# Gate projection of the first attention block split into two 64-row contraction halves that run side by side on the PE array

A Trainium2 kernel in raw Bass, reviewed for correctness before it was run.

## The reference

~~~python
import numpy as np
import jax
import jax.numpy as jnp
def _softmax(x, axis=-1):
    return jax.nn.softmax(x, axis=axis)
def _gelu(x):
    return jax.nn.gelu(x, approximate=True)
def _silu(x):
    return jax.nn.silu(x)
def _sigmoid(x):
    return jax.nn.sigmoid(x)
def _layernorm(x, axis=-1, eps=1e-05):
    m = jnp.mean(x, axis=axis, keepdims=True)
    v = jnp.var(x, axis=axis, keepdims=True)
    return (x - m) / jnp.sqrt(v + eps)
def _scatter_add(tgt, idx, src, axis=0):
    return tgt.at[idx].add(src)
def _segment_sum(src, seg, n):
    return jax.ops.segment_sum(src, seg, n)
kernel_name = 'mk_hybrid_d1_jaxref_r8_b0eea7'
def setup_inputs(seed: int=0):
    np.random.seed(seed)
    _w = jnp.asarray
    def _L0_attn_a_setup():
        import jax, jax.numpy as jnp
        import numpy as np
        B, S, D = (4, 512, 128)
        GROUP = 32
        HEAD = 128
        INNER = 256
        key = jax.random.key(seed)
        ks = jax.random.split(key, 16)
        s = 0.02
        return {'x': jax.random.normal(ks[0], (B, S, D), jnp.float32), 'Wv': jax.random.normal(ks[1], (D, INNER), jnp.float32) * s, 'bv': jnp.zeros((INNER,), jnp.float32), 'Wg': jax.random.normal(ks[2], (D, INNER), jnp.float32) * s, 'bg': jnp.zeros((INNER,), jnp.float32), 'Win': jax.random.normal(ks[3], (D, HEAD), jnp.float32) * s, 'bin_': jnp.zeros((HEAD,), jnp.float32), 'Wout': jax.random.normal(ks[4], (INNER, D), jnp.float32) * s, 'bout': jnp.zeros((D,), jnp.float32), 'g_qq': 1.0 + jax.random.normal(ks[5], (HEAD,), jnp.float32) * s, 'b_qq': jnp.zeros((HEAD,), jnp.float32), 'g_qk': 1.0 + jax.random.normal(ks[6], (HEAD,), jnp.float32) * s, 'b_qk': jnp.zeros((HEAD,), jnp.float32), 'g_lq': 1.0 + jax.random.normal(ks[7], (HEAD,), jnp.float32) * s, 'b_lq': jnp.zeros((HEAD,), jnp.float32), 'g_lk': 1.0 + jax.random.normal(ks[8], (HEAD,), jnp.float32) * s, 'b_lk': jnp.zeros((HEAD,), jnp.float32)}
    _L0_attn_a_in = _L0_attn_a_setup()
    def _L0_attn_b_setup():
        import jax, jax.numpy as jnp
        import numpy as np
        B, S, D = (2, 256, 128)
        H, P = (16, 64)
        NUM_OUT = 128
        key = jax.random.key(seed)
        ks = jax.random.split(key, 9)
        sc = 0.05
        return {'x': jax.random.normal(ks[0], (B, S, D), jnp.float32), 'q_w': jax.random.normal(ks[1], (H, P, D), jnp.float32) * sc, 'q_b': jax.random.normal(ks[2], (H, 1, P), jnp.float32) * sc, 'k_w': jax.random.normal(ks[3], (H, P, D), jnp.float32) * sc, 'k_b': jax.random.normal(ks[4], (H, 1, P), jnp.float32) * sc, 'v_w': jax.random.normal(ks[5], (H, P, D), jnp.float32) * sc, 'v_b': jax.random.normal(ks[6], (H, 1, P), jnp.float32) * sc, 'l_w': jax.random.normal(ks[7], (NUM_OUT, P * H), jnp.float32) * sc, 'l_b': jax.random.normal(ks[8], (1, NUM_OUT), jnp.float32) * sc}
    _L0_attn_b_in = _L0_attn_b_setup()
    def _L0_ffn_setup():
        import jax, jax.numpy as jnp
        import numpy as np
        K = 2
        CAP_FACTOR = 1.25
        key = jax.random.key(seed)
        ks = jax.random.split(key, 6)
        B, T, C, H, E = (8, 256, 128, 512, 8)
        return {'x': jax.random.normal(ks[0], (B, T, C), dtype=jnp.float32), 'Wr': jax.random.normal(ks[1], (C, E), dtype=jnp.float32) * 0.02, 'W1': jax.random.normal(ks[2], (E, C, H), dtype=jnp.float32) * 0.02, 'b1': jax.random.normal(ks[3], (E, H), dtype=jnp.float32) * 0.02, 'W2': jax.random.normal(ks[4], (E, H, C), dtype=jnp.float32) * 0.02, 'b2': jax.random.normal(ks[5], (E, C), dtype=jnp.float32) * 0.02}
    _L0_ffn_in = _L0_ffn_setup()
    _d = {'L0_attn_a_x': _L0_attn_a_in['x'], 'L0_attn_a_Wv': _L0_attn_a_in['Wv'], 'L0_attn_a_bv': _L0_attn_a_in['bv'], 'L0_attn_a_Wg': _L0_attn_a_in['Wg'], 'L0_attn_a_bg': _L0_attn_a_in['bg'], 'L0_attn_a_Win': _L0_attn_a_in['Win'], 'L0_attn_a_bin_': _L0_attn_a_in['bin_'], 'L0_attn_a_Wout': _L0_attn_a_in['Wout'], 'L0_attn_a_bout': _L0_attn_a_in['bout'], 'L0_attn_a_g_qq': _L0_attn_a_in['g_qq'], 'L0_attn_a_b_qq': _L0_attn_a_in['b_qq'], 'L0_attn_a_g_qk': _L0_attn_a_in['g_qk'], 'L0_attn_a_b_qk': _L0_attn_a_in['b_qk'], 'L0_attn_a_g_lq': _L0_attn_a_in['g_lq'], 'L0_attn_a_b_lq': _L0_attn_a_in['b_lq'], 'L0_attn_a_g_lk': _L0_attn_a_in['g_lk'], 'L0_attn_a_b_lk': _L0_attn_a_in['b_lk'], 'L0_attn_b_q_w': _L0_attn_b_in['q_w'], 'L0_attn_b_q_b': _L0_attn_b_in['q_b'], 'L0_attn_b_k_w': _L0_attn_b_in['k_w'], 'L0_attn_b_k_b': _L0_attn_b_in['k_b'], 'L0_attn_b_v_w': _L0_attn_b_in['v_w'], 'L0_attn_b_v_b': _L0_attn_b_in['v_b'], 'L0_attn_b_l_w': _L0_attn_b_in['l_w'], 'L0_attn_b_l_b': _L0_attn_b_in['l_b'], 'L0_ffn_Wr': _L0_ffn_in['Wr'], 'L0_ffn_W1': _L0_ffn_in['W1'], 'L0_ffn_b1': _L0_ffn_in['b1'], 'L0_ffn_W2': _L0_ffn_in['W2'], 'L0_ffn_b2': _L0_ffn_in['b2']}
    _x0 = _d['L0_attn_a_x']
    _d['L0_attn_a_x'] = jax.random.normal(jax.random.fold_in(jax.random.key(seed), 1), (4, 1024, 128), dtype=_x0.dtype)
    del _x0
    return _d
def reference(L0_attn_a_x, L0_attn_a_Wv, L0_attn_a_bv, L0_attn_a_Wg, L0_attn_a_bg, L0_attn_a_Win, L0_attn_a_bin_, L0_attn_a_Wout, L0_attn_a_bout, L0_attn_a_g_qq, L0_attn_a_b_qq, L0_attn_a_g_qk, L0_attn_a_b_qk, L0_attn_a_g_lq, L0_attn_a_b_lq, L0_attn_a_g_lk, L0_attn_a_b_lk, L0_attn_b_q_w, L0_attn_b_q_b, L0_attn_b_k_w, L0_attn_b_k_b, L0_attn_b_v_w, L0_attn_b_v_b, L0_attn_b_l_w, L0_attn_b_l_b, L0_ffn_Wr, L0_ffn_W1, L0_ffn_b1, L0_ffn_W2, L0_ffn_b2):
    def _L0_attn_a_ref(x, Wv, bv, Wg, bg, Win, bin_, Wout, bout, g_qq, b_qq, g_qk, b_qk, g_lq, b_lq, g_lk, b_lk):
        import jax, jax.numpy as jnp
        import numpy as np
        B, S, D = (4, 512, 128)
        GROUP = 32
        HEAD = 128
        INNER = 256
        b, s, d = x.shape
        g = s // GROUP
        xc = x.reshape(b, g, GROUP, d)
        v = jax.nn.silu(xc @ Wv + bv)
        gate = jax.nn.silu(xc @ Wg + bg)
        x_ = jax.nn.silu(xc @ Win + bin_)
        quad_q = x_ * g_qq + b_qq
        quad_k = x_ * g_qk + b_qk
        lin_q = x_ * g_lq + b_lq
        lin_k = x_ * g_lk + b_lk
        scale = jnp.asarray(INNER ** 0.5, x.dtype)
        attn = jnp.einsum('bgns,bgms->bgnm', quad_q, quad_k) / scale
        causal_mask = jnp.triu(jnp.ones((GROUP, GROUP), bool), 1)
        attn = jnp.where(causal_mask, 0.0, attn)
        attn = jnp.square(jax.nn.relu(attn))
        v_quad = jnp.einsum('bgnm,bgme->bgne', attn, v)
        kv = jnp.einsum('bgcs,bgce->bgse', lin_k, v)
        kv = jnp.cumsum(kv, axis=1) - kv
        v_lin = jnp.einsum('bgcs,bgse->bgce', lin_q, kv)
        o = (v_quad + v_lin) * gate
        o = o @ Wout + bout
        return o.reshape(b, s, d)
    def _L0_attn_b_ref(x, q_w, q_b, k_w, k_b, v_w, v_b, l_w, l_b):
        import jax, jax.numpy as jnp
        import numpy as np
        B, S, D = (2, 256, 128)
        H, P = (16, 64)
        NUM_OUT = 128
        q = jnp.einsum('bsd,hpd->bhsp', x, q_w) + q_b
        k = jnp.einsum('bsd,hpd->bhsp', x, k_w) + k_b
        v = jnp.einsum('bsd,hpd->bhsp', x, v_w) + v_b
        scores = jnp.einsum('bhqp,bhkp->bhqk', q, k) / jnp.sqrt(jnp.float32(P))
        attn = jax.nn.softmax(scores, axis=2)
        ctx = jnp.einsum('bhqk,bhkp->bqhp', attn, v)
        concat = ctx.reshape(ctx.shape[0], ctx.shape[1], H * P)
        out = concat @ l_w.T + l_b
        return out
    def _L0_ffn_ref(x, Wr, W1, b1, W2, b2):
        import jax, jax.numpy as jnp
        import numpy as np
        K = 2
        CAP_FACTOR = 1.25
        B, T, C = x.shape
        E = Wr.shape[1]
        capacity = int(T / E * CAP_FACTOR)
        probs = jax.nn.softmax(x @ Wr, axis=-1)
        topk_probs, topk_experts = jax.lax.top_k(probs, K)
        S = T * K
        e_flat = topk_experts.reshape(B, S)
        p_flat = topk_probs.reshape(B, S)
        x_rep = jnp.repeat(x, K, axis=1)
        onehot = jax.nn.one_hot(e_flat, E, dtype=jnp.int32)
        pos_all = jnp.cumsum(onehot, axis=1) - onehot
        pos = jnp.take_along_axis(pos_all, e_flat[..., None], axis=-1)[..., 0]
        keep = pos < capacity
        pos_c = jnp.minimum(pos, capacity - 1)
        b_idx = jnp.broadcast_to(jnp.arange(B)[:, None], (B, S))
        buf = jnp.zeros((E, B, capacity, C), dtype=x.dtype)
        buf = buf.at[e_flat, b_idx, pos_c].add(x_rep * keep[..., None].astype(x.dtype))
        h = jax.nn.relu(jnp.einsum('ebnc,ech->ebnh', buf, W1) + b1[:, None, None, :])
        y = jnp.einsum('ebnh,ehc->ebnc', h, W2) + b2[:, None, None, :]
        y_tok = y[e_flat, b_idx, pos_c]
        y_tok = y_tok * keep[..., None].astype(x.dtype) * p_flat[..., None]
        out = y_tok.reshape(B, T, K, C).sum(axis=2)
        return out
    x = L0_attn_a_x
    x = x + _L0_attn_a_ref(_layernorm(x, axis=-1), L0_attn_a_Wv, L0_attn_a_bv, L0_attn_a_Wg, L0_attn_a_bg, L0_attn_a_Win, L0_attn_a_bin_, L0_attn_a_Wout, L0_attn_a_bout, L0_attn_a_g_qq, L0_attn_a_b_qq, L0_attn_a_g_qk, L0_attn_a_b_qk, L0_attn_a_g_lq, L0_attn_a_b_lq, L0_attn_a_g_lk, L0_attn_a_b_lk)
    x = x + _L0_ffn_ref(_layernorm(x, axis=-1), L0_ffn_Wr, L0_ffn_W1, L0_ffn_b1, L0_ffn_W2, L0_ffn_b2)
    x = x + _L0_attn_b_ref(_layernorm(x, axis=-1), L0_attn_b_q_w, L0_attn_b_q_b, L0_attn_b_k_w, L0_attn_b_k_b, L0_attn_b_v_w, L0_attn_b_v_b, L0_attn_b_l_w, L0_attn_b_l_b)
    x = x + _L0_ffn_ref(_layernorm(x, axis=-1), L0_ffn_Wr, L0_ffn_W1, L0_ffn_b1, L0_ffn_W2, L0_ffn_b2)
    return x
_drawn_inputs = setup_inputs
def setup_inputs(seed=0):
    import zlib
    import numpy as np
    out = dict(_drawn_inputs(seed))
    spreads = {'L0_attn_a_bv': (0.0, 0.1),
     'L0_attn_a_bg': (0.0, 0.1),
     'L0_attn_a_bin_': (0.0, 0.1),
     'L0_attn_a_bout': (0.0, 0.1),
     'L0_attn_a_b_qq': (0.0, 0.1),
     'L0_attn_a_b_qk': (0.0, 0.1),
     'L0_attn_a_b_lq': (0.0, 0.1),
     'L0_attn_a_b_lk': (0.0, 0.1)}
    factors = {}
    for name, (base, spread) in spreads.items():
        noise = np.random.default_rng([zlib.crc32(name.encode()), seed]).standard_normal(out[name].shape)
        drawn = base * np.exp(spread * noise) if base else spread * noise
        out[name] = jnp.asarray(drawn.astype(out[name].dtype))
    for name, factor in factors.items():
        out[name] = (out[name] * factor).astype(out[name].dtype)
    return out
~~~

## The kernel before

This version passed the check below.

Parts that the change does not touch are left out, as marked.

~~~python
from contextlib import ExitStack
import concourse.bass as bass
from concourse import mybir
F32 = mybir.dt.float32
F32R = mybir.dt.float32r
BF16 = mybir.dt.bfloat16
U32 = mybir.dt.uint32
I32 = mybir.dt.int32
ALU = mybir.AluOpType
ACT = mybir.ActivationFunctionType
X_AXIS = mybir.AxisListType.X
P = 128
B = 4
S = 1024
T = S // P
HALF = 512
GROUP = 32
INNER = 256
EH = INNER // P
E = 8
CAP = int(S / E * 1.25)
HID = 512
HC = HID // P
SLOTS = E * CAP
ST = SLOTS // P
HEADS = 16
HD = 64
PAIRS = HEADS // 2
EPS = 1e-5
NEWTON = 3
SKIPPED = float(4 * B * SLOTS)
WQ, WQ2, WK, WV = 0, P, 2 * P, 3 * P
def bass_hybrid(nc, x, wv, bv, wg, win, wout, bout, cols_a, wr, w1, b1, w2, b2, wqkv, bqk, bvv, wl, bl, out):
    with ExitStack() as keep:
        def sb(name, shape, dt=F32, stack=keep):
            return stack.enter_context(nc.sbuf_tensor(name, shape, dt))
        def sem(name):
            return keep.enter_context(nc.semaphore(name))
        bank = keep.enter_context(nc.psum_tensor("bank", [P, 8, HALF], F32))
        xres = sb("xres", [P, B * T, P])
        xhat = sb("xhat", [P, T, P])
        xhat_r = sb("xhat_r", [P, T, P])
        xT = sb("xT", [P, S])
        xT_r = sb("xT_r", [P, S])
        ident = sb("ident", [P, P])
        stats = sb("stats", [P, B * T, 6])
        meanvar = sb("meanvar", [P, B * T, 2])
        rstd = sb("rstd", [P, B * T])
        half_var = sb("half_var", [P, B * T])
        varp = sb("varp", [P, B * T])
        newton = sb("newton", [P, B * T])
        shift = sb("shift", [P, B * T])
        magic = sb("magic", [P, B * T], I32)
        warm = sb("warm", [P, 1])
        warmed = sem("warmed")
        w1_sb = sb("w1_sb", [P, E, HID])
        w2_sb = sb("w2_sb", [P, E, HC, P])
        b1_sb = sb("b1_sb", [P, E * HC])
        b2_sb = sb("b2_sb", [P, E])
        wr_sb = sb("wr_sb", [P, E])
        before = sb("before", [P, P], BF16)
        ones = sb("ones", [P, P], BF16)
        rev = sb("rev", [P, E])
        rowbase = sb("rowbase", [P, B, E])
        slot_no = sb("slot_no", [P, CAP])
        bl_sb = sb("bl_sb", [P, P])
        bout_sb = sb("bout_sb", [P, P])
        wl_sb = sb("wl_sb", [P, PAIRS, P])
        bqk_sb = sb("bqk_sb", [P, PAIRS, 3])
        bvv_sb = sb("bvv_sb", [P, PAIRS, P])
        wqkv_sb = sb("wqkv_sb", [P, PAIRS, 4 * P])
        xslots = nc.dram_tensor("xslots", [B * SLOTS, P], F32, kind="Internal").ap()
        owners = nc.dram_tensor("owners", [B * SLOTS, 2], F32, kind="Internal").ap()
        yslots = nc.dram_tensor("yslots", [B * SLOTS, P], F32, kind="Internal").ap()
        load_x0 = [sem("load_x00"), sem("load_x01")]
        load_x = sem("load_x")
        load_a = sem("load_a")
        load_w = sem("load_w")
        load_f = sem("load_f")
        load_r = sem("load_r")
        load_c = sem("load_c")
        a_split = sem("a_split")
        c_bias = sem("c_bias")
        consts = sem("consts")
        magic_set = sem("magic_set")
        pool_step = sem("pool_step")
        dve_step = sem("dve_step")
        zeroed = sem("zeroed")
        la_xhat, la_tr, la_xT, la_hi, la_lo = (sem(n) for n in ("la_xhat", "la_tr", "la_xT", "la_hi", "la_lo"))
        lf_xhat, lf_tr, lf_xT = (sem(n) for n in ("lf_xhat", "lf_tr", "lf_xT"))
        la_rstd, lf_rstd = sem("la_rstd"), sem("lf_rstd")
        a_bias, a_lq = sem("a_bias"), sem("a_lq")
        a_xproj, a_gproj, a_vproj, a_lktr = sem("a_xproj"), sem("a_gproj"), sem("a_vproj"), sem("a_lktr")
        a_sq, a_sl, a_kv, a_o, a_out = sem("a_sq"), sem("a_sl"), sem("a_kv"), sem("a_o"), sem("a_out")
        a_xs, a_gs, a_v, a_lkt, a_usq = sem("a_xs"), sem("a_gs"), sem("a_v"), sem("a_lkt"), sem("a_usq")
        a_feat, a_vbias, a_u, a_at = sem("a_feat"), sem("a_vbias"), sem("a_u"), sem("a_at")
        a_state, a_gated, a_res = sem("a_state"), sem("a_gated"), sem("a_res")
        f_lg, f_pos, f_str, f_h, f_y, f_ytr = (sem(n) for n in ("f_lg", "f_pos", "f_str", "f_h", "f_y", "f_ytr"))
        f_sub, f_exp, f_m, f_idx = sem("f_sub"), sem("f_exp"), sem("f_m"), sem("f_idx")
        f_kept = sem("f_kept")
        f_plc = sem("f_plc")
        f_xs, f_ha, f_ya, f_ys = (sem(n) for n in ("f_xs", "f_ha", "f_ya", "f_ys"))
        f_sc, f_ld, f_st, f_comb = (sem(n) for n in ("f_sc", "f_ld", "f_st", "f_comb"))
        f_ga = [sem("f_ga0"), sem("f_ga1")]
        f_gq = [sem(f"f_gq{q}") for q in range(4)]
        f_gb = [sem("f_gb0"), sem("f_gb1")]
        c_dup = [sem("c_dup0"), sem("c_dup1")]
        c_first, c_second = ([sem(f"{n}{h}") for h in range(2)] for n in ("c_first", "c_second"))
        c_proj, c_hi, c_pev = (sem(n) for n in ("c_proj", "c_hi", "c_pev"))
        c_low, c_high, c_phalf, g_half = sem("c_low"), sem("c_high"), sem("c_phalf"), sem("g_half")
        c_qk, c_max, c_exp, c_vs, c_av = (sem(n) for n in ("c_qk", "c_max", "c_exp", "c_vs", "c_av"))
        c_ctx = [sem("c_ctx0"), sem("c_ctx1")]
        c_out, c_res = sem("c_out"), sem("c_res")
        m_xhat, m_tr, m_xT = (sem(n) for n in ("m_xhat", "m_tr", "m_xT"))
        g_full, g_free, g_xhat, g_exp, g_chosen, g_idx = (sem(n) for n in ("g_full", "g_free", "g_xhat", "g_exp", "g_chosen", "g_idx"))
        g_sc, g_ld, g_st, g_comb = (sem(n) for n in ("g_sc", "g_ld", "g_st", "g_comb"))
        g_ga = [sem("g_ga0"), sem("g_ga1")]
        g_late = sem("g_late")
        la_warm, la_half = sem("la_warm"), sem("la_half")
        t_hi, t_lo, t_oh = sem("t_hi"), sem("t_lo"), sem("t_oh")
        t_own, t_ld, t_w, t_sum, t_res = (sem(n) for n in ("t_own", "t_ld", "t_w", "t_sum", "t_res"))
        t_rows, t_ahi, t_alo = sem("t_rows"), sem("t_ahi"), sem("t_alo")
        stored = sem("stored")
        waits = sem("waits")
        def hold(engine, s, value):
            engine.wait_ge(s, value)
            engine.sem_inc(waits, 1)
        class Steps:
            def __init__(self, engine, s):
                self.engine, self.sem, self.n = engine, s, 0
            def wait(self):
                self.engine.wait_ge(self.sem, self.n)
            def done(self, ins):
                self.n = self.n + 1
                ins.then_inc(self.sem, 1)
            def then(self, ins):
                self.done(ins)
                self.wait()
        per_row = {
            a_xproj: 2, a_gproj: 4, a_vproj: 4, a_lktr: 2, a_sq: 2, a_sl: 2, a_kv: 4, a_o: 4, a_out: 2,
            a_xs: 2, a_gs: 4, a_v: 4, a_lkt: 2, a_usq: 2, a_feat: 3, a_lq: 1, a_vbias: 4, a_u: 2, a_at: 2, a_state: T - 1,
            a_gated: 4, a_res: 2,
            f_lg: 1, f_pos: 1, f_str: 3, f_h: E, f_y: E, f_ytr: 3, f_sub: 1, f_exp: 1, f_m: 1, f_idx: 1,
            f_xs: 3, f_ha: E, f_ya: E, f_ys: 3, f_ld: 16, f_st: 16, f_comb: 2 * T,
        }
        LN_ROUTE, LN_MAIN, LN_NEXT, LN_BESIDE = 0, 5, 2, 4
        N_ROUTE, N_MAIN = T, [3 * T, 3 * T, 0, 2 * T]
        def shift_vector(v, step, c0, done, n=T):
            c = slice(c0, c0 + n)
            step.wait()
            nc.vector.scalar_tensor_tensor(out=shift[:, c], in0=meanvar[:, c, 0], scalar=-1.0, in1=rstd[:, c],
                                           op0=ALU.mult, op1=ALU.mult).then_inc(done, 1)
        def a_stats_vector(v, step, row):
            stats_vector(v, step, N_MAIN[row], row, range(T))
            aggr_vector(v, step, N_MAIN[row])
        RSTD_PIECES = 3 + 3 * NEWTON
        def rstd_piece(v, step, c0, n, i):
            c = slice(c0, c0 + n)
            y, z = rstd[:, c], newton[:, c]
            step.wait()
            if i == 0:
                step.done(nc.vector.tensor_scalar(varp[:, c], meanvar[:, c, 1], EPS, None, ALU.add))
            elif i == 1:
# ... lines 164 to 224 left out
        def xT_scalar(a, row, bk):
            for h in range(2):
                c = slice(h * HALF, (h + 1) * HALF)
                a.wait_ge(la_tr, 2 * row + h + 1)
                nc.scalar.activation(xT[:, c], bank[:, bk + h, :], ACT.Copy).then_inc(la_xT, 1)
                a.wait_ge(la_xT, 2 * row + h + 1)
                nc.scalar.activation(xT_hi[:, c], xT[:, c], ACT.Copy).then_inc(la_hi, 1)
        def xT_lo_vector(v, row):
            for h in range(2):
                c = slice(h * HALF, (h + 1) * HALF)
                v.wait_ge(la_hi, 2 * row + h + 1)
                nc.vector.tensor_tensor(xT_lo[:, c], xT[:, c], xT_hi[:, c].bitcast(F32), ALU.subtract).then_inc(la_lo, 1)
        def half_turned(xh, half, bk):
            for t in range(4):
# ... lines 239 to 254 left out
        def cols(i, n=P):
            return slice(i * n, (i + 1) * n)
        stage_f = keep
        def small(name, dt=F32):
# ... lines 259 to 263 left out
        halves_4, halves_2 = (sb(f"halves_{n}", [P, 2 * T, n], stack=stage_f) for n in (4, 2))
        nmax, rsum, rinv, rk = (sb(n, [P, T], stack=stage_f) for n in ("nmax", "rsum", "rinv", "rk"))
        ptop = sb("ptop", [P, 2, T], stack=stage_f)
        kept = sb("kept", [P, 2, T], stack=stage_f)
# ... lines 268 to 279 left out
        POS_A, POS_F = (5, HALF - T * E), (1, 0)
        TR = [(2, 0, 4), (3, 4, 8), (4, 8, ST)]
# ... lines 282 to 304 left out
        AHEAD = [(0, 0, 4), (1, 4, 8), (0, 8, ST)]
        TR_AHEAD = [(0, 0, 4), (1, 4, 8), (7, 8, ST)]
# ... lines 307 to 323 left out
        def experts_tensor(pe, m, beside, residual=None, turned=TR, begun=False, following=None):
# ... lines 325 to 353 left out
            beside(E)
            if following is not None:
                begin_tensor(pe, m + 1, following)
                pe.wait_ge(f_xs, 3 * (m + 2))
            pe.wait_ge(f_ya, E * (m + 1))
            for bk, lo, hi in turned if following is None else TR_AHEAD:
                for i in range(lo, hi):
                    ins = nc.tensor.transpose(bank[:, bk, cols(i - lo)], yT[:, cols(i)], ident[:])
# ... lines 362 to 386 left out
        def first_norm_scalar(a):
            def beside(e):
                if e == E:
                    for h in range(2):
                        c = slice(h * HALF, (h + 1) * HALF)
                        a.wait_ge(m_tr, h + 1)
                        nc.scalar.activation(xT[:, c], bank[:, LN_MAIN + h, :], ACT.Copy).then_inc(m_xT, 1)
# ... lines 394 to 448 left out
        def choose_vector(v, step, m):
# ... lines 450 to 456 left out
            for k in range(2):
                step.then(nc.vector.tensor_reduce(ptop[:, k, :], p_now[:], X_AXIS, ALU.max))
                step.then(nc.vector.tensor_tensor(eq[:], p_now[:], over_e(ptop[:, k, :]), ALU.is_equal))
                step.then(nc.vector.tensor_tensor(key[:], eq[:], rev[:].unsqueeze(1).to_broadcast([P, T, E]), ALU.mult))
                step.then(nc.vector.tensor_reduce(rk[:], key[:], X_AXIS, ALU.max))
                step.then(nc.vector.tensor_tensor(oh[:, k], key[:], over_e(rk[:]), ALU.is_equal))
                if k == 0:
                    step.then(nc.vector.scalar_tensor_tensor(out=pr2[:], in0=oh[:, 0], scalar=-2.0, in1=pr[:],
# ... lines 465 to 530 left out
        def scatter_in_attention(p, m, next_row=None):
# ... lines 532 to 544 left out
                scatter(p, m, [5 + k])
            for k in range(4):
                hold(p, a_o, 4 * r + k + 1)
                scatter(p, m, [7 + k])
                if k == 1 and next_row is not None:
                    bias_gpsimd(p, next_row)
            for h in range(2):
                hold(p, a_out, 2 * r + h + 1)
                scatter(p, m, [11 + h])
        def scatter_in_next(p, m):
            r = m + 3
            hold(p, a_xproj, 2 * r + 2)
            scatter(p, m, [13])
            for k in range(2):
                hold(p, a_gproj, 4 * r + 2 * k + 2)
                scatter(p, m, [14 + k])
        def beside_expert(p, i):
            hold(p, f_h, E + i + 1)
        def gather(p, step, m, b):
            hold(p, f_comb, 2 * T * m)
            step.then(nc.gpsimd.tensor_copy(row_g[:].rearrange("p k t -> p (k t)"),
                                            row_ring[:, bass.ds(b, 1), :].rearrange("p a c -> p (a c)")))
            hold(p, f_st, 16 * (m + 1))
            for q in range(4):
                for k in range(2):
                    beside_expert(p, 11 + 2 * q + k)
                    for t in (2 * q, 2 * q + 1):
                        nc.gpsimd.indirect_dma_start(out=yg[:, k, t, :], out_offset=None, in_=yslots[:, :],
                                                     in_offset=bass.IndirectOffsetOnAxis(ap=row_g[:, k, t:t + 1], axis=0),
                                                     bounds_check=B * SLOTS - 1, oob_is_err=False).then_inc(f_gq[q], 16)
        def load_slots(sp, m, b):
            hold(sp, f_st, 16 * m)
            hold(sp, f_sc, 256 * m)
            sp.dma_start(slots_sb[:], xslots[bass.ds(b * SLOTS, SLOTS), :].rearrange("(i p) c -> p i c", p=P)).then_inc(f_ld, 16)
        def store_slots(sp, m, b):
            hold(sp, f_ys, 3 * (m + 1))
            sp.dma_start(yslots[bass.ds(b * SLOTS, SLOTS), :].rearrange("(i p) c -> p i c", p=P), slots_sb[:]).then_inc(f_st, 16)
        stage_a = ExitStack()
        xhat_r1 = sb("xhat_r1", [P, T, P], stack=stage_a)
        xT_hi, xT_lo = (sb(n, [P, S], F32R, stack=stage_a) for n in ("xT_hi", "xT_lo"))
        wa_sb = sb("wa_sb", [P, P + 2 * INNER], stack=stage_a)
        wa_hi, wa_lo = (sb(n, [P, P + 2 * INNER], F32R, stack=stage_a) for n in ("wa_hi", "wa_lo"))
        WG, WVA = P, P + INNER
        wout_sb = sb("wout_sb", [P, EH, P], stack=stage_a)
        bv_sb = sb("bv_sb", [P, INNER], stack=stage_a)
        ca = sb("ca", [P, 11], stack=stage_a)
        m_quad = sb("m_quad", [P, P], stack=stage_a)
        m_lin = sb("m_lin", [P, P], stack=stage_a)
        base = sb("base", [P, S], stack=stage_a)
        qqT, qkT, lqT, lkT = (sb(n, [P, S], stack=stage_a) for n in ("qqT", "qkT", "lqT", "lkT"))
        gateT = sb("gateT", [P, EH, S], stack=stage_a)
        vact = sb("vact", [P, T, INNER], stack=stage_a)
        lk = sb("lk", [P, T, P], stack=stage_a)
        relu_m = sb("relu_m", [P, S], stack=stage_a)
        attnT = sb("attnT", [P, S], stack=stage_a)
        state = sb("state", [P, T, INNER], stack=stage_a)
        V_BANK = [6, 7, 0, 1]
        KV_BANK = [6, 6, 7, 7, 4, 4, 5]
        slots2, slots3 = (buf[:].rearrange("p t c -> p (t c)")[:, 0:SLOTS].rearrange("p (i c) -> p i c", c=P) for buf in (vact, state))
        def a_tensor(pe, row, route=None, places=None, turn=False, slots=None):
            r = row + 1
            for h in range(2):
                pe.wait_ge(la_hi, 2 * row + h + 1)
                x_hi, x_lo, o = xT_hi[:, cols(h, HALF)], xT_lo[:, cols(h, HALF)], bank[:, 1 - h, :]
                nc.tensor.matmul(o, wa_hi[:, 0:P], x_hi, start=True, stop=False)
                nc.tensor.matmul(o, wa_lo[:, 0:P], x_hi, start=False, stop=False)
                pe.wait_ge(la_lo, 2 * row + h + 1)
                nc.tensor.matmul(o, wa_hi[:, 0:P], x_lo, start=False, stop=True).then_inc(a_xproj, 1)
            def gate(e):
                c = slice(WG + e * P, WG + (e + 1) * P)
                for h in range(2):
                    x_hi, x_lo, o = xT_hi[:, cols(h, HALF)], xT_lo[:, cols(h, HALF)], bank[:, 4 - 2 * e + h, :]
                    nc.tensor.matmul(o, wa_hi[:, c], x_hi, start=True, stop=False)
                    nc.tensor.matmul(o, wa_lo[:, c], x_hi, start=False, stop=False)
                    nc.tensor.matmul(o, wa_hi[:, c], x_lo, start=False, stop=True).then_inc(a_gproj, 1)
            def values(half):
                if half == 0:
                    pe.wait_ge(a_res, 2 * r)
                else:
                    pe.wait_ge(a_xs, 2 * r + 2)
                for t in range(4 * half, 4 * half + 4):
                    x_hi, x_lo, o = xT_hi[:, cols(t)], xT_lo[:, cols(t)], bank[:, V_BANK[t // 2], cols(t % 2, INNER)]
                    nc.tensor.matmul(o, x_hi, wa_hi[:, WVA:], start=True, stop=False)
                    nc.tensor.matmul(o, x_hi, wa_lo[:, WVA:], start=False, stop=False)
                    ins = nc.tensor.matmul(o, x_lo, wa_hi[:, WVA:], start=False, stop=True)
                    if t % 2:
                        ins.then_inc(a_vproj, 1)
            gate(1)
            if places is not None:
                positions(pe, places + 1, POS_A)
            values(0)
            if places is not None:
                pe.wait_ge(f_kept, places + 1)
            gate(0)
            values(1)
            pe.wait_ge(a_gs, 4 * r + 4)
            pe.wait_ge(a_feat, 3 * r + 1)
            for t in range(T):
                ins = nc.tensor.transpose(bank[:, 4 + t // 4, cols(t % 4)], lkT[:, cols(t)], ident[:])
                if t % 4 == 3:
                    ins.then_inc(a_lktr, 1)
            pe.wait_ge(a_feat, 3 * r + 3)
            for t in range(T):
                ins = nc.tensor.matmul(bank[:, 2 + t // 4, cols(t % 4)], qkT[:, cols(t)], qqT[:, cols(t)],
                                       start=True, stop=True)
                if t % 4 == 3:
                    ins.then_inc(a_sq, 1)
            pe.wait_ge(a_lq, r + 1)
            pe.wait_ge(a_vbias, 4 * r + 4)
            for t in range(T):
                ins = nc.tensor.matmul(bank[:, t // 4, cols(t % 4)], lkT[:, cols(t)], lqT[:, cols(t)],
                                       start=True, stop=True)
                if t % 4 == 3:
                    ins.then_inc(a_sl, 1)
            pe.wait_ge(a_v, 4 * r + 4)
            pe.wait_ge(a_lkt, 2 * r + 2)
            for t in range(T - 1):
                ins = nc.tensor.matmul(bank[:, KV_BANK[t], cols(t % 2, INNER)], lk[:, t, :], vact[:, t, :],
                                       start=True, stop=True)
                if t % 2 or t == T - 2:
                    ins.then_inc(a_kv, 1)
            pe.wait_ge(a_at, 2 * r + 2)
            for e in range(EH):
                for t in range(T):
                    o = bank[:, (2 if e == 0 else 0) + t // 4, cols(t % 4)]
                    ins = nc.tensor.matmul(o, vact[:, t, cols(e)], attnT[:, cols(t)], start=True, stop=(t == 0))
                    if t > 0:
                        if e == 0:
                            pe.wait_ge(a_state, 7 * r + t)
                        ins = nc.tensor.matmul(o, state[:, t, cols(e)], lqT[:, cols(t)], start=False, stop=True)
                    if t % 4 == 3:
                        ins.then_inc(a_o, 1)
                if e == 0 and route is not None:
                    route_turn_tensor(pe, route, LN_BESIDE)
            if turn:
                pe.wait_ge(a_gated, 4 * r + 2)
                a_turn_tensor(pe, row + 1, LN_NEXT)
            if route is not None:
                pe.wait_ge(load_r, 16)
                logits_tensor(pe, route, 5)
            if slots is not None:
                pe.wait_ge(a_state, 7 * (r + 1))
                pe.wait_ge(a_gated, 4 * r + 2)
                slots_tensor(pe, slots, slots_sb, TR)
            pe.wait_ge(a_gated, 4 * r + 4)
# ... lines 690 to 695 left out
        def a_scalar(a, row, route=None, turn=False):
# ... lines 697 to 700 left out
            for n, e in enumerate((1, 0)):
                for h in range(2):
                    a.wait_ge(a_gproj, 4 * r + 2 * n + h + 1)
                    nc.scalar.activation(gateT[:, e, cols(h, HALF)], bank[:, 4 - 2 * e + h, :], ACT.Silu,
                                         bias=ca[:, e:e + 1]).then_inc(a_gs, 1)
# ... lines 706 to 714 left out
            for h in range(2):
                a.wait_ge(a_u, 2 * r + h + 1)
                nc.scalar.activation(relu_m[:, cols(h, HALF)], relu_m[:, cols(h, HALF)], ACT.Square).then_inc(a_usq, 1)
            if route is not None:
                route_norm_scalar(a, route)
            if turn:
                a_rows_scalar(a, row + 1)
            if route is not None:
                route_turn_scalar(a, route, LN_BESIDE)
            if turn:
                xT_scalar(a, row + 1, LN_NEXT)
            if route is not None:
                probs_scalar(a, route + 1)
        def a_residual_vector(v, row):
# ... lines 729 to 735 left out
        def a_vector(v, step, row, route=None, places=None):
            r = row + 1
            def beside(i):
                if route is not None:
                    route_rstd_piece(v, step, route, i)
            def second(i):
# ... lines 742 to 745 left out
            else:
                a_residual_vector(v, row - 1)
            if places is not None:
                kept_vector(v, step, places + 1, POS_A)
            if route is not None:
                stats_vector(v, step, N_ROUTE, route, range(T))
                aggr_vector(v, step, N_ROUTE)
# ... lines 753 to 806 left out
            if row == 0:
                a_stats_vector(v, step, 2)
            if route is not None:
                logits_vector(v, step, route + 1, 5)
            if row < B - 1:
                xT_lo_vector(v, row + 1)
            if route is not None:
                choose_vector(v, step, route + 1)
            if row == B - 1:
# ... lines 816 to 830 left out
        SC = [(0, 1), (2, 3)]
        CX = (4, 5)
        PJ = (6, 7)
        FIRST_PJ = (7, 6, 5, 2, 4, 5)
        STEPS = PAIRS * T
        LAST = B * STEPS - 1
        NPAIRS = B * PAIRS
        def rows(h):
            return slice(h * HD, (h + 1) * HD)
        def chunks_of(b):
            out = {13: ("xr", 0), 14: ("xr", 1), 15: ("lg", 0), 19: ("pos", 0)}
# ... lines 842 to 851 left out
        LONG = ("lg", "down")
        CHUNK = {}
# ... lines 854 to 858 left out
        def project(pe, pi, k, bk):
# ... lines 860 to 867 left out
            if k < 4:
                c = (WK, WK, WQ, WQ2)[k]
                for h in range(2):
                    ins = nc.tensor.matmul(bank[rows(h), bk, :], wqkv_sb[:, row, c + h * HD:c + (h + 1) * HD], xT_c[:, cols(k % 2, HALF)],
                                           start=True, stop=True)
            else:
                for t in range(4):
                    for h in range(2):
                        ins = nc.tensor.matmul(bank[rows(h), bk, cols(t)], xT_c[:, cols(8 * (k - 4) + 2 * t + h, HD)],
                                               wqkv_sb[:, row, WV:WV + P], start=True, stop=True)
            ins.then_inc(c_proj, 1)
# ... lines 879 to 884 left out
        def project_piece(g, r, first, t):
# ... lines 886 to 888 left out
            if k < 4:
                c = (WK, WK, WQ, WQ2)[k]
                n = HALF // 2 if split(g) else HALF
                for h in range(2):
                    ins = nc.tensor.matmul(bank[rows(h), PJ[0] + t, 0:n], wqkv_sb[rows(r), row, c + h * HD:c + (h + 1) * HD],
                                           xT_c[rows(r), k % 2 * HALF + t * n:k % 2 * HALF + (t + 1) * n], start=first, stop=not first)
                return ins
            bk, i, n = (PJ[0] + t // 2, t % 2, 2) if split(g) else (PJ[0], t, 4)
            for h in range(2):
                ins = nc.tensor.matmul(bank[rows(h), bk, cols(i)], xT_c[rows(r), cols(8 * (k - 4) + 2 * t + h, HD)],
                                       wqkv_sb[rows(r), row, WV:WV + P], start=first and i == 0, stop=not first and i == n - 1)
            return ins
        def out_piece(g, r, first, t):
            pi, k = g // T - 1, g % T - 6
            bk, i, n = (PJ[0] + t // 2, t % 2, 2) if split(g) else (PJ[0], t, 4)
            for h in range(2):
                ins = nc.tensor.matmul(bank[rows(h), bk, cols(i)], ctxT[pi % 2][rows(r), cols(8 * k + 2 * t + h, HD)],
                                       wl_sb[rows(r), pi % PAIRS, :], start=first and i == 0, stop=not first and i == n - 1)
            return ins
# ... lines 908 to 911 left out
        def out_tensor(pe, pi, n, bk):
# ... lines 913 to 915 left out
            for t in range(4):
                for h in range(2):
                    ins = nc.tensor.matmul(bank[rows(h), bk, cols(t)], ctxT[pi % 2][:, cols(8 * n + 2 * t + h, HD)], wl_sb[:, pi % PAIRS, :],
                                           start=True, stop=True)
            ins.then_inc(c_out, 1)
# ... lines 921 to 928 left out
        def qk_evac(a, pi, k, src):
# ... lines 930 to 933 left out
            dst = (kst if k < 2 else qst)[par][:, cols(k % 2, HALF)].rearrange("p (b c) -> p b c", c=HALF // 2)
            c, scale = ((2, 1.0), (2, 1.0), (0, HD ** -0.5), (1, HD ** -0.5))[k]
            nc.scalar.activation(dst, src, ACT.Identity, bias=bqk_sb[:, row, c:c + 1], scale=scale).then_inc(c_hi, 1)
        def v_evac(v, pi, k, src):
# ... lines 938 to 941 left out
        def score_part(pe, g, h, half):
# ... lines 943 to 956 left out
            for c in range(2):
                ins = nc.tensor.matmul(bank[rows(c), SC[h][n], :], kk[r, cols(2 * j + c, HD)], qst[pi % 2][r, cols(n, HALF)],
                                       start=True, stop=True)
            if half == 1:
# ... lines 961 to 997 left out
        def scale_v(v, step, g):
# ... lines 999 to 1001 left out
            if g > 1:
                v.wait_ge(c_av, g - 1)
            nc.vector.tensor_tensor(vsc[s][:].rearrange("p (h c) -> p h c", c=HD),
                                    vst[pi % 2][:, j, :].rearrange("p (h c) -> p h c", c=HD),
                                    zinv[:, 2 * s:2 * s + 2].unsqueeze(2).to_broadcast([P, 2, HD]), ALU.mult).then_inc(c_vs, 1)
        def ctx_low_vector(v, pi):
            v.wait_ge(c_av, T * (pi + 1))
# ... lines 1009 to 1051 left out
        def turned(bk, lo, hi, src, r):
            for t in range(lo, hi):
                for c in range(2):
                    ins = nc.tensor.matmul(bank[rows(c), bk, cols(2 * t + r, HD)], src(t)[rows(r), rows(c)], ident[rows(r), rows(r)],
                                           start=True, stop=True)
            return ins
        def chunk_piece(pe, g, r, first, q):
# ... lines 1059 to 1072 left out
            elif kind == "lg":
                for t in (2 * q, 2 * q + 1):
                    for h in range(2):
                        ins = nc.tensor.matmul(bank[rows(h), bk, t * E:(t + 1) * E], xT_r[rows(r), cols(2 * t + h, HD)], wr_sb[rows(r), :],
                                               start=first and t == 0, stop=not first and t == T - 1)
            elif kind == "pos":
# ... lines 1079 to 1083 left out
                for t in (range(3) if q == 0 else range(3, T - 1)):
                    for c in range(2):
                        ins = nc.tensor.matmul(pos[rows(c), t + 1:T, :], ones[rows(r), rows(c)],
                                               chosen[rows(r), t:t + 1, :].to_broadcast([HD, T - 1 - t, E]),
                                               start=False, stop=not first and t == T - 2)
            elif kind == "up":
                e = i // 2
                for h in range(2):
                    ins = nc.tensor.matmul(bank[rows(h), bk, cols(q, CAP)], w1_sb[rows(r), e, cols(4 * (i % 2) + 2 * q + h, HD)],
                                           xsT[rows(r), cols(e, CAP)], start=first and q == 0, stop=not first and q == 1)
            else:
# ... lines 1095 to 1139 left out
        def newton_vector(v, step, c0, rounds, first, n=T):
            c = slice(c0, c0 + n)
            y, z = rstd[:, c], newton[:, c]
            step.wait()
# ... lines 1144 to 1195 left out
        def f_route_vector(v, step, b, piece):
# ... lines 1197 to 1199 left out
            def best(k, p_now):
                step.then(nc.vector.tensor_reduce(ptop[:, k, :], p_now[:], X_AXIS, ALU.max))
                step.then(nc.vector.tensor_tensor(eq[:], p_now[:], over_e(ptop[:, k, :]), ALU.is_equal))
                step.then(nc.vector.tensor_tensor(key[:], eq[:], rev[:].unsqueeze(1).to_broadcast([P, T, E]), ALU.mult))
                step.then(nc.vector.tensor_reduce(rk[:], key[:], X_AXIS, ALU.max))
                step.then(nc.vector.tensor_tensor(oh[:, k], key[:], over_e(rk[:]), ALU.is_equal))
            if piece == 0:
                v.wait_ge(g_full, n_lg + 1)
# ... lines 1208 to 1263 left out
        COMBINE_AT = 36
# ... lines 1265 to 1404 left out
        def c_vector(v, step):
            v.wait_ge(load_c, 48)
            bq = bqk_sb[:, :, 0:2]
            nc.vector.tensor_scalar(bq, bq, HD ** -0.5, None, ALU.mult).then_inc(c_bias, 1)
            c_norm_vector(v, step, 0, 7)
            for h in range(2):
# ... lines 1411 to 1440 left out
        def store_third(sp, h):
            hold(sp, g_comb, 2 * T * B - 4 * (1 - h))
            r = slice((B - 2) * S + h * HALF, (B - 2) * S + (h + 1) * HALF)
            sp.dma_start(out[r, :].rearrange("(t p) c -> p t c", p=P),
                         xres[:, (B - 2) * T + 4 * h:(B - 2) * T + 4 * h + 4, :]).then_inc(stored, 16)
# ... lines 1446 to 1450 left out
        def c_sync(sp):
            first_swap(sp)
            store_slots(sp, 3, 2)
            for g in range(LAST + 1):
# ... lines 1455 to 1457 left out
                fb = (b - 1) % B
                slots = slice(fb * SLOTS, (fb + 1) * SLOTS)
                if s == 31:
                    if b == 0:
# ... lines 1462 to 1545 left out
        SPREAD = [(0, 0, 4), (1, 4, 8), (5, 8, ST)]
        def split_last(p, step):
            hold(p, lf_xhat, 2 * B)
            for h in range(2):
                t = slice(4 * h, 4 * h + 4)
                nc.gpsimd.tensor_copy(xh_hi[:, t, :], xhat_r[:, t, :]).then_inc(t_hi, 1)
                p.wait_ge(t_hi, h + 1)
# ... lines 1553 to 1597 left out
        TR_LAST = [(0, 0, 4), (1, 4, 7), (2, 7, ST)]
        ANSWERS = (3, 4, 5, 6)
# ... lines 1600 to 1657 left out
        def spread_tensor(pe, m):
            pe.wait_ge(t_lo, 2)
            for t in range(T):
                pe.wait_ge(t_oh, t + 1)
                for bk, lo, hi in SPREAD:
                    for part in (xh_hi, xh_lo):
                        ins = nc.tensor.matmul(bank[:, bk, 0:(hi - lo) * P], part[:, t, :],
                                               oh_t[t][:, lo * P:hi * P],
                                               start=(t == 0 and part is xh_hi), stop=(t == T - 1 and part is xh_lo))
                    if t == T - 1:
                        ins.then_inc(f_str, 1)
# ... lines 1669 to 1687 left out
        def _(sp):
# ... lines 1689 to 1722 left out
            for h in range(2):
                if h == 0:
                    store_third(sp, 0)
                hold(sp, t_res, 2 * (h + 1))
                r = slice((B - 1) * S + h * HALF, (B - 1) * S + (h + 1) * HALF)
                sp.dma_start(out[r, :].rearrange("(t p) c -> p t c", p=P),
                             xres[:, (B - 1) * T + 4 * h:(B - 1) * T + 4 * h + 4, :]).then_inc(stored, 16)
# ... lines 1730 to 1732 left out
        def _(p):
# ... lines 1734 to 1751 left out
            for g in range(P // GROUP):
                r = slice(g * GROUP, (g + 1) * GROUP)
                step.then(nc.gpsimd.memset(m_quad[r, r], float(INNER) ** -0.5))
                if g < P // GROUP - 1:
# ... lines 1756 to 1762 left out
            p.wait_ge(a_split, 1)
            nc.gpsimd.tensor_tensor(wa_lo[:], wa_sb[:], wa_hi[:].bitcast(F32), ALU.subtract).then_inc(a_split, 1)
            p.wait_ge(load_a, 64)
            p.wait_ge(la_lo, 2)
# ... lines 1767 to 1792 left out
        def _(a):
            a.wait_ge(magic_set, 2)
            nc.scalar.activation(warm[:], warm[:], ACT.Silu).then_inc(warmed, 1)
            a.wait_ge(load_w, 48)
            nc.scalar.activation(wa_hi[:], wa_sb[:], ACT.Copy).then_inc(a_split, 1)
            a.wait_ge(la_warm, 1)
            xhat_scalar(N_MAIN[0], 0, xhat, 1, la_half)
# ... lines 1800 to 1871 left out
ZEROED = 16 * (2 * (B * ST // T) + 1)
def kernel(**inputs):
# ... lines 1874 to 1880 left out
    cols_a = np.stack([*attn("bg").reshape(EH, P), attn("bin_")] +
                      [attn(n) for n in ("g_qq", "b_qq", "g_qk", "b_qk", "g_lq", "b_lq", "g_lk", "b_lk")], axis=1)
    def pairs(c, swap):
        w, b = get(f"attn_b_{c}_w").reshape(PAIRS, 2, HD, P), get(f"attn_b_{c}_b").reshape(PAIRS, 2, HD)
        w, b = (w[:, ::-1], b[:, ::-1]) if swap else (w, b)
        return w.reshape(PAIRS, P, P).transpose(2, 0, 1), b.reshape(PAIRS, P).T
    parts = [pairs(c, swap) for c, swap in (("q", False), ("q", True), ("k", False), ("v", False))]
    wqkv = np.stack([w for w, b in parts], axis=2).reshape(P, PAIRS, 4 * P)
    bqk = np.stack([b for w, b in parts[:3]], axis=2)
# ... lines 1890 to 1898 left out
    args = {n: nc.dram_tensor("in_" + n, a.shape, mybir.dt.from_np(a.dtype), kind="ExternalInput").ap() for n, a in arrays.items()}
    result = nc.dram_tensor("out_x", (B * S, P), F32, kind="ExternalOutput").ap()
# ... lines 1901 to 1904 left out
~~~

## The change

The gate projection computes each 512-column half as three float32r products over 128 contraction rows. The new form cuts the contraction into two 64-row halves, so that two matmuls can occupy separate row groups of the PE array at once, each accumulating into its own PSUM bank. After the three terms the two row halves exchange banks and finish the sums. A new semaphore `a_ghalf` separates the two passes, so that different row tiles never write one bank together.

~~~diff
--- before.py
+++ after.py
@@ -89,8 +89,9 @@
         la_xhat, la_tr, la_xT, la_hi, la_lo = (sem(n) for n in ("la_xhat", "la_tr", "la_xT", "la_hi", "la_lo"))
         lf_xhat, lf_tr, lf_xT = (sem(n) for n in ("lf_xhat", "lf_tr", "lf_xT"))
         la_rstd, lf_rstd = sem("la_rstd"), sem("lf_rstd")
         a_bias, a_lq = sem("a_bias"), sem("a_lq")
+        a_ghalf = sem("a_ghalf")
         a_xproj, a_gproj, a_vproj, a_lktr = sem("a_xproj"), sem("a_gproj"), sem("a_vproj"), sem("a_lktr")
         a_sq, a_sl, a_kv, a_o, a_out = sem("a_sq"), sem("a_sl"), sem("a_kv"), sem("a_o"), sem("a_out")
         a_xs, a_gs, a_v, a_lkt, a_usq = sem("a_xs"), sem("a_gs"), sem("a_v"), sem("a_lkt"), sem("a_usq")
         a_feat, a_vbias, a_u, a_at = sem("a_feat"), sem("a_vbias"), sem("a_u"), sem("a_at")
@@ -611,13 +612,20 @@
                 pe.wait_ge(la_lo, 2 * row + h + 1)
                 nc.tensor.matmul(o, wa_hi[:, 0:P], x_lo, start=False, stop=True).then_inc(a_xproj, 1)
             def gate(e):
                 c = slice(WG + e * P, WG + (e + 1) * P)
-                for h in range(2):
-                    x_hi, x_lo, o = xT_hi[:, cols(h, HALF)], xT_lo[:, cols(h, HALF)], bank[:, 4 - 2 * e + h, :]
-                    nc.tensor.matmul(o, wa_hi[:, c], x_hi, start=True, stop=False)
-                    nc.tensor.matmul(o, wa_lo[:, c], x_hi, start=False, stop=False)
-                    nc.tensor.matmul(o, wa_hi[:, c], x_lo, start=False, stop=True).then_inc(a_gproj, 1)
+                for swap in range(2):
+                    if swap:
+                        pe.wait_ge(a_ghalf, 2 * r + 2 - e)
+                    for w, x in ((wa_hi, xT_hi), (wa_lo, xT_hi), (wa_hi, xT_lo)):
+                        for k in range(2):
+                            h, rk = (k + swap) % 2, slice(k * HD, (k + 1) * HD)
+                            ins = nc.tensor.matmul(bank[:, 4 - 2 * e + h, :], w[rk, c], x[rk, cols(h, HALF)],
+                                                   start=(swap == 0 and x is xT_hi and w is wa_hi), stop=(swap == 1 and x is xT_lo))
+                            if swap and x is xT_lo:
+                                ins.then_inc(a_gproj, 1)
+                    if swap == 0:
+                        ins.then_inc(a_ghalf, 1)
             def values(half):
                 if half == 0:
                     pe.wait_ge(a_res, 2 * r)
                 else:
~~~

## The check

The check is the build for the chip, then a run in the instruction-level simulator with its race detector on. The run must end, and the outputs must be finite and agree with the reference within bounds. The ways it can end:

A. it passes
B. a data race: two accesses to the same memory (SBUF, PSUM or DRAM) that nothing orders, a PSUM bank conflict among them
C. a semaphore race: a wait that different increments can meet, or an increment or clear that is not ordered with a wait and can change what the wait sees
D. deadlock or hang: instructions wait on each other for ever, whether the build finds the cycle, the simulator stops, or the run times out
E. NaN or inf turns up in an output or on the way
F. wrong values: finite, but they differ from the reference by more than the check allows
G. a read of memory that was never written or still holds another tile's data, or an access out of bounds
H. the build refuses the kernel: no space, an operand or instruction that the hardware rules do not allow, or a check of the builder such as low-precision accumulation
I. the chip stops the program with an error

## The review, before the run

**Semaphore counts, `a_ghalf` (least trust).** The only increment is `ins.then_inc(a_ghalf, 1)`, once per `gate` call at the end of pass 0. The only wait is `pe.wait_ge(a_ghalf, 2 * r + 2 - e)`, on the same engine. Each row calls `gate(1)`, then `gate(0)`, with `r = row + 1`.

Rows are numbered from 0: `N_MAIN` has four entries, and the `la_hi` waits use `2 * row + h + 1`. In row 0, r is 1. `gate(1)` raises `a_ghalf` to 1, then waits for 2 + 2 - 1 = 3. The next increment is in `gate(0)`, behind this wait on the same in-order queue. No other engine increments it.

The formula would be right if `a_ghalf` started at 2. Other semaphores counted with `r` do seem to start one row ahead. `values(0)` waits `a_res` for `2 * r` = 2 in row 0, before any residual. `a_gs` must reach `4 * r + 4` = 8 after four activations. `a_state` waits `7 * r + t`. Since the earlier version passed, these must be preset, and the `per_row` table lists exactly those amounts (`a_res: 2`, `a_gs: 4`, `a_state: T - 1`). Semaphores outside the table, such as `la_hi` and `f_sc`, are counted from zero.

The preset code is not shown, but the change adds no `a_ghalf` entry to `per_row`. So `a_ghalf` starts at 0. PE stops in the first gate of row 0, `a_gproj` never advances, ScalarE stops at its gate wait, and the rest follows. A zero-based wait would be `2 * row + 2 - e`.

**Order of `a_gproj` against its readers.** This is a second fault, hidden behind the first. In pass 1, k=0 has h=1 and k=1 has h=0. The first `a_gproj` increment therefore announces bank `4 - 2 * e + 1`, and the second announces bank `4 - 2 * e`.

ScalarE waits for `4 * r + 2 * n + h + 1` and reads bank `4 - 2 * e + h`, with h=0 first. It would read the h=0 bank after the increment of the h=1 bank, while the last h=0 matmul may still be writing. If the `a_ghalf` wait were met, this would be a PSUM race.

**Row tiles on one bank.** In pass 0, rows 0-63 write the h=0 bank and rows 64-127 the h=1 bank; pass 1 exchanges them. The TensorE page of the Trainium skill says matmuls complete in program order, so an increment on the last pass-0 matmul covers both halves. The separation is sound apart from its count.

**Accumulation flags.** `start` is true only for pass 0 with `wa_hi` and `xT_hi`, once per bank. `stop` falls on the last `xT_lo` term of pass 1. Each bank receives six products: three terms times two row halves. Full 128-partition outputs keep the written bits consistent. Safe.

**Operands.** `w[rk, c]` and `x[rk, ...]` start at the same partition, 0 or 64. The output is [128, 512] in one bank. `HD` is 64, assigned at module level. The x projection has already waited for both halves of `la_hi` and `la_lo`. Safe.

**Bank reuse.** `gate(1)` still uses banks 2 and 3, `gate(0)` banks 4 and 5. The wait on `f_kept` before `gate(0)` remains, as does the `a_gated` wait at the end of the previous row. Both banks are now opened together, but no wait stood between them before. Safe.

**Numerics and resources.** Only the order of fp32 accumulation changes. The declarations come to about 130 semaphores, under the 256 on the core, of which some are reserved.

Chances: A 0.03, B 0.09, C 0.01, D 0.84, E 0.005, F 0.01, G 0.005, H 0.01, I 0.00.

Forecast: D

## The result

The version deadlocked.

~~~text
DeadlockException: Deadlock detected!
simulate(): machine quiescent with 76 timeline(s) still parked — deadlock:
  core 0 I-1660: parked on SemWait { wait: SyncWait { sync_type: semaphore, id: 130, ant_name: Some("a_gproj"), wait_mode: sem_ge_imm, wait_value: Some(5), wait_reg: None }, receive_overhead_ns: 8 }
  core 0 I-1662: parked on DeviceAcquire { device: Engine { engine: Activation, component: WAIT_STAGE }, role: OTHER, parts: DeviceParts { mask: 65535, mode: 0 } }
  core 0 I-1664: parked on DeviceAcquire { device: Engine { engine: Activation, component: WAIT_STAGE }, role: OTHER, parts: DeviceParts { mask: 65535, mode: 0 } }
  core 0 I-1666: parked on DeviceAcquire { device: Engine { engine: Activation, component: WAIT_STAGE }, role: OTHER, parts: DeviceParts { mask: 65535, mode: 0 } }
  core 0 I-1668: parked on DeviceAcquire { device: Engine { engine: Activation, component: WAIT_STAGE }, role: OTHER, parts: DeviceParts { mask: 65535, mode: 0 } }
  core 0 I-1670: parked on DeviceAcquire { device: Engine { engine: Activation, component: WAIT_STAGE }, role: OTHER, parts: DeviceParts { mask: 65535, mode: 0 } }
  core 0 I-1672: parked on DeviceAcquire { device: Engine { engine: Activation, component: WAIT_STAGE }, role: OTHER, parts: DeviceParts { mask: 65535, mode: 0 } }
  core 0 I-1674: parked on DeviceAcquire { device: Engine { engine: Activation, component: WAIT_STAGE }, role: OTHER, parts: DeviceParts { mask: 65535, mode: 0 } }
  core 0 I-1676: parked on DeviceAcquire { device: Engine { engine: Activation, component: WAIT_STAGE }, role: OTHER, parts: DeviceParts { mask: 65535, mode: 0 } }
  core 0 I-1684: parked on DeviceAcquire { device: Engine { engine: Activation, component: ISSUE_QUEUE }, role: OTHER, parts: DeviceParts { mask: 65535, mode: 0 } }
  core 0 I-386: parked on SemWait { wait: SyncWait { sync_type: semaphore, id: 116, ant_name: Some("la_xhat"), wait_mode: sem_ge_imm, wait_value: Some(4), wait_reg: None }, receive_overhead_ns: 35 }
  core 0 I-388: parked on DeviceAcquire { device: Engine { engine: Pool, component: WAIT_STAGE }, role: OTHER, parts: DeviceParts { mask: 65535, mode: 0 } }
  core 0 I-390: parked on DeviceAcquire { device: Engine { engine: Pool, component: WAIT_STAGE }, role: OTHER, parts: DeviceParts { mask: 65535, mode: 0 } }
  core 0 I-392: parked on DeviceAcquire { device: Engine { engine: Pool, component: WAIT_STAGE }, role: OTHER, parts: DeviceParts { mask: 65535, mode: 0 } }
  core 0 I-393: parked on DeviceAcquire { device:
~~~

## The repair

A later version passed the same check. Against the failing version:

~~~diff
--- before.py
+++ after.py
@@ -609,22 +609,23 @@
                 x_hi, x_lo, o = xT_hi[:, cols(h, HALF)], xT_lo[:, cols(h, HALF)], bank[:, 1 - h, :]
                 nc.tensor.matmul(o, wa_hi[:, 0:P], x_hi, start=True, stop=False)
                 nc.tensor.matmul(o, wa_lo[:, 0:P], x_hi, start=False, stop=False)
                 pe.wait_ge(la_lo, 2 * row + h + 1)
                 nc.tensor.matmul(o, wa_hi[:, 0:P], x_lo, start=False, stop=True).then_inc(a_xproj, 1)
             def gate(e):
                 c = slice(WG + e * P, WG + (e + 1) * P)
                 for swap in range(2):
                     if swap:
-                        pe.wait_ge(a_ghalf, 2 * r + 2 - e)
+                        pe.wait_ge(a_ghalf, 2 * row + 2 - e)
                     for w, x in ((wa_hi, xT_hi), (wa_lo, xT_hi), (wa_hi, xT_lo)):
-                        for k in range(2):
-                            h, rk = (k + swap) % 2, slice(k * HD, (k + 1) * HD)
+                        for h in range(2):
+                            k = (h + swap) % 2
+                            rk = slice(k * HD, (k + 1) * HD)
                             ins = nc.tensor.matmul(bank[:, 4 - 2 * e + h, :], w[rk, c], x[rk, cols(h, HALF)],
                                                    start=(swap == 0 and x is xT_hi and w is wa_hi), stop=(swap == 1 and x is xT_lo))
                             if swap and x is xT_lo:
                                 ins.then_inc(a_gproj, 1)
                     if swap == 0:
                         ins.then_inc(a_ghalf, 1)
             def values(half):
                 if half == 0:
                     pe.wait_ge(a_res, 2 * r)
~~~

## Why

The fault is a semaphore wait two counts above anything the engine has raised when it reaches that wait:

`pe.wait_ge(a_ghalf, 2 * r + 2 - e)`

`a_tensor` sets `r = row + 1`. The only increment is `ins.then_inc(a_ghalf, 1)`, once per `gate` call at the end of the pass with `swap == 0`. Each row calls `gate(1)` and later `gate(0)`.

In row 0, r is 1. In code order, TensorE does the following:

1. The x projection runs.
2. `gate(1)`, pass 0: six matmuls into banks 2 and 3. The last one raises `a_ghalf` from 0 to 1.
3. `gate(1)`, the wait: 2·1 + 2 − 1 = 3.
4. `gate(1)`, pass 1: the matmuls that raise `a_gproj`.
5. `values(0)`, then `gate(0)`, whose pass 0 would raise `a_ghalf` to 2.

Step 3 stands before every other increment on the same engine. Even the one in step 5 would leave the count at 2. The third increment belongs to `gate(1)` of row 1. TensorE therefore waits for its own later work. Row number `row` would meet the same gap: `gate(1)` has produced 2·row + 1 and asks for 2·row + 3.

ScalarE follows. Its gate loop waits with `a.wait_ge(a_gproj, 4 * r + 2 * n + h + 1)`. With r = 1, n = 0 and h = 0 that is 5, the value in the first parked line. The increment that should satisfy it is in step 4, behind the TensorE wait. The Activation lines after it are queued behind that wait.

The offset r suits semaphores that start one row ahead. The code already needed this before the change: `values(0)` waits for `a_res` at `2 * r`, which is 2 in row 0 with no row finished. `per_row` lists `a_res: 2` and `a_gproj: 4`, but has no entry for `a_ghalf`. The code that applies the table is in the lines left out. That `a_ghalf` starts at 0 is inferred from the missing entry, the deadlock and the repair.

The cure is `2 * row + 2 - e`. In row 0 it asks for 1 in `gate(1)` and 2 in `gate(0)`, and in row 1 for 3 and 4. These are exactly the counts reached at the end of each pass 0. The wait still separates the passes, so the repair does not merely silence the check.

The other changed lines make h the loop variable, with `k = (h + swap) % 2`. They do not affect the deadlock. They put the pass 1 increments in bank order, h = 0 first, as ScalarE reads them. In the failing version the first `a_gproj` increment of pass 1 announced the h = 1 bank. With only the wait corrected, ScalarE could read the h = 0 bank before its last matmul had finished. No run of that combination is shown.

The printed message is cut off. It shows neither the TensorE wait nor what keeps Pool at `la_xhat` 4, and that second chain is not traced here.

## On a chip

It would hang on a chip too: the wait sits ahead of the only instructions that could satisfy it, on one in-order instruction stream. This rests on the code and on the page "Debugging Trainium Hangs" of the Trainium skill, which names an unsatisfiable set of semaphore waits as a cause of hangs. No chip run is shown.

## The review in hindsight

The review was right about both the letter and the cause. The deciding step was to put row 0 into the wait, "waits for 2 + 2 - 1 = 3", and then ask why other r-based waits work. It found the preset amounts in `per_row` and saw that "the change adds no `a_ghalf` entry to `per_row`". It also named the cure, `2 * row + 2 - e`, which the repair uses.

It found the reversed `a_gproj` order as a separate fault behind the deadlock, and the repair changes those lines as well.

It says the next increment is in `gate(0)`, behind the wait. That increment would bring the count only to 2, and the third lies in row 1. This agrees with the review's remark that the formula would be right if `a_ghalf` started at 2.

## What to carry to other kernels

When a new semaphore is added to a kernel whose other waits carry an offset, find out which semaphores start above zero, and put the first trip's numbers into the new wait. Where one engine both waits on a semaphore and is the only one to increment it, the wait must ask for no more than the starting value plus what that engine has raised earlier in its own code order. When loop order is permuted, check that the n-th increment still announces the buffer that the reader takes n-th.
